# A change to a kernel

A Trainium2 kernel in raw Bass. Each change is traced through the code before it is run; then its result is given, and at the end why.

## The inputs

From the reference program:

~~~python
kernel_name = 'mk_macaron_d1_jaxref_r8_3e8491'
~~~

The reference program's inputs, by name, type and shape:

~~~text
L0_attn_x: float32 [8, 256, 256]
L0_attn_wq_idx: float32 [256, 2048]
L0_attn_wk_idx: float32 [256, 128]
L0_attn_w_iw: float32 [256, 16]
L0_attn_wq: float32 [256, 2048]
L0_attn_wk: float32 [256, 128]
L0_attn_wv: float32 [256, 128]
L0_attn_wo: float32 [2048, 256]
L0_ffn_gate_w: float32 [256, 8]
L0_ffn_w_gate: float32 [8, 256, 176]
L0_ffn_w_up: float32 [8, 256, 176]
L0_ffn_w_down: float32 [8, 176, 256]
L0_ffn_sw_gate: float32 [256, 352]
L0_ffn_sw_up: float32 [256, 352]
L0_ffn_sw_down: float32 [352, 256]
~~~

## The kernel

This version passes the check below. Parts that the changes do not touch are left out, as marked.

~~~python
import numpy as np
import concourse.bass as bass
import concourse.mybir as mybir
from collections import Counter
from contextlib import ExitStack
T = 2048
D = 256
NG = 4
GT = 512
NH = 16
NE = 8
HE = 176
NT = 39
BLOCK = 2432
PLACES = ([4608 + BLOCK * e for e in range(8)], [0, 2432, 4864, 8192, 10624, 13056, 16384, 18816])
ROOM = 2176
SPARE = NE * ROOM
BATCHES = (((0, 1), (2, 3)), ((0, 1), (2,), (3,)))
NEG = -1e30
MARK = -3e38
SCALE = float(128) ** -0.5
EPS = 1e-5
TILES = [(b, h, 384 * b + 128 * h, 128 * (h + 1)) for b in range(2) for h in range(2)]
def order():
    pend = []
    def bring(*names):
        return [("bring", q) for q in names]
    def split(eh, el, *names):
        return [("split", q, eh, el) for q in names]
    def norm(key, g, at, eng):
        return [(p, key, 4 * g, 4, at) for p in ("stats", "rough", "moments")] + [("centre", key, g, at, eng)]
    def part(n, q):
        return ("ex", n, q // 2, q % 2)
    def collect(n, *tiles):
        pend.extend(tiles)
        return [("collect", n, i) for i in tiles]
    def add(n, k):
        out = [("add", n, i) for i in pend[:k]]
        del pend[:k]
        return out
    def scatters(n, *groups):
        return [("scatter", n, i) for g in groups for i in range(4 * g, 4 * g + 4)]
    def shared(n, groups, fills):
# ... lines 44 to 69 left out
            yield from fills(j)
    def prefetch(n):
        return [("fetch", n, j) for j in range(4)]
    yield from [("load", "x0"), ("load", "ident"), ("load", "gw"), ("load", "iw"), ("load", "upper"), ("load", "row0")]
    yield from bring(("sh", 0, 0)) + [("load", "x1")] + bring(("sh", 0, 1))
    yield from [("load", "x2"), ("load", "x3"), ("blank", 0)]
    yield from norm("m0", 0, 0, "dve")
    yield from split("act", "dve", ("sh", 0, 0)) + [("gates",)]
    yield ("flip", "m0", 0, 6, 7)
    yield ("logits", 0, 0, 6)
    yield from split("act", "dve", ("sh", 0, 1)) + bring(("sh", 0, 2))
    yield from [(p, "m0", 4, 12, 4) for p in ("stats", "rough", "moments")] + [("centre", "m0", 1, 4, "act")]
    yield ("flip", "m0", 1, 4, 5)
    yield ("logits", 0, 1, 7)
    def fill1(s, late):
        if not late:
            if 1 <= s < 9:
                yield from split("act", "dve", part(0, 2 * s - 2), part(0, 2 * s - 1))
            if s < 8:
                yield from bring(part(0, 2 * s), part(0, 2 * s + 1))
        if (s, late) == (0, 0):
            yield from split("act", "dve", ("sh", 0, 2)) + [("centre", "m0", 2, 8, "act"), ("pick", 0, 0), ("sel", 0, 0)]
        elif (s, late) == (0, 1):
            yield ("centre", "m0", 3, 12, "act")
        elif (s, late) == (1, 0):
            yield from [("count", 0, 0, 6), ("place", 0, 0, 6)] + scatters(0, 0, 1)
        elif (s, late) == (1, 1):
            yield ("flip", "m0", 2, 6, 7)
        elif (s, late) == (2, 0):
            yield ("logits", 0, 2, 6)
        elif (s, late) == (2, 1):
            yield ("flip", "m0", 3, 6, 7)
        elif (s, late) == (3, 0):
            yield from [("logits", 0, 3, 6), ("pick", 0, 1), ("sel", 0, 1)]
        elif (s, late) == (4, 0):
            yield from [("count", 0, 1, 7), ("place", 0, 1, 7)] + scatters(0, 2, 3) + [("tables", 0)]
        elif (s, late) == (5, 0):
            yield from [("offs", 0, 6), ("zfill", 0)]
        elif (s, late) == (6, 0):
            yield ("slots", 0)
        elif (s, late) == (9, 1):
            yield from prefetch(0)
    yield from shared(0, [0, 2, 3], fill1)
    def fill2(j):
        if j == 3:
            yield ("choose", 0)
        names = [("sm", 0), ("sm", 1)] + [("wqi", k) for k in range(2, 8)]
        if j >= 6 and j % 4 == 2:
            i = (j - 6) // 4
            if i and i <= len(names):
                yield from split("pool", "pool", names[i - 1])
            if i < len(names):
                yield from bring(names[i])
    yield from sparse(0, fill2)
    def fill3(s, late):
        if not late:
            if s == 0:
                yield from collect(0, 0, 1, 2, 3)
            rest = [("wqi", 0), ("wqi", 1), ("sm", 2)]
            if s < 3:
                yield from bring(rest[s])
            if 1 <= s < 4:
                yield from split("act", "dve", rest[s - 1])
        elif s >= 2:
            yield from add(0, 1 if s < 4 else 2)
# ... lines 135 to 138 left out
    def weigh(name):
        return bring(name) + split("pool", "pool", name)
    def early(h):
        if h == 0:
            yield from collect(0, 4)
# ... lines 144 to 169 left out
    def begin_topk(g):
        left.extend((what, g, b, r) for b in range(2) for what, r in [("best", r) for r in range(4)] + [("mask", 0)])
        return [("causal", g, 0), ("causal", g, 1)]
    def drip(k):
        out = left[:k]
        del left[:k]
        return out
    nextq = [0]
    def ahead_to(U):
        while nextq[0] <= min(U, 63):
            yield ("q", nextq[0])
            nextq[0] += 1
# ... lines 182 to 202 left out
        at = lambda g: [(p, "m1", 4 * g, 4, 4 * g) for p in ("stats", "rough", "moments")]
# ... lines 204 to 209 left out
        elif U in (44, 45, 46):
# ... lines 211 to 306 left out
    def fill4(s, late):
# ... lines 308 to 311 left out
                yield from bring(part(1, 2 * s + 6), part(1, 2 * s + 7))
        if (s, late) == (0, 0):
            yield from norm("m1", 3, 12, "dve")
        elif (s, late) == (1, 0):
            yield ("flip", "m1", 3, 6, 7)
        elif (s, late) == (2, 0):
            yield from [("logits", 1, 3, 6), ("pick", 1, 2), ("sel", 1, 2)]
# ... lines 319 to 327 left out
    yield from sparse(1, lambda j: [("choose", 1)] if j == 3 else [])
    def fill5(s, late):
        if late:
            yield from collect(1, *range(4 * s, min(4 * s + 4, 16)))
            if s:
                yield from add(1, 4)
    yield from shared(1, [3], fill5)
    yield from add(1, 16)
def buffer(key, g):
    return {"m0": (0, 1, 2, 3), "a": (1, 1, 1, 1), "q": (4, 4, 4, 4), "m1": (1, 0, 1, 0)}[key][g]
def slot(key, g):
    return {"m0": (0, 1, 2, 3), "a": (0, 1, 1, 1), "q": (0, 0, 0, 1), "m1": (4, 5, 0, 1)}[key][g]
def turned(which, g):
    return "q" if which and g in (1, 2) else "a"
def task(st):
    n, g, i = st[1:4]
    return 3 * ((0, 3, 1, 2), (0, 1, 2, 3))[n][g] + i
# ... lines 345 to 373 left out
    n, at, whole = Counter(), {}, {}
    left = {}
    for st in stages:
        at[st] = dict(n)
# ... lines 378 to 403 left out
    def __init__(self, e):
        self.e, self.had = e, {}
    def wait_ge(self, sem, value):
        if value > self.had.get(sem.name, 0):
            self.e.wait_ge(sem, value)
            self.had[sem.name] = value
def macaron_kernel(nc, x, cst_in, row_in, gw_in, wsh_in, wex_in, wqi_in, ws_in, wiw_in, wq_in, wo_in, out):
# ... lines 411 to 415 left out
    ALU = mybir.AluOpType
    ACT = mybir.ActivationFunctionType
    AX = mybir.AxisListType
    stages = list(order())
    at, whole = tally(stages)
    ctx = ExitStack()
    with ctx:
        def sb(name, shape, dt=f32, stack=ctx):
            return stack.enter_context(nc.sbuf_tensor(name, shape, dt))
        def dram(name, shape, dt=f32):
            return nc.dram_tensor(name, shape, dt, kind="Internal").ap()
        def carve(arena, o, shape):
            v = arena[:, o:o + int(np.prod(shape))]
            if len(shape) == 2:
                v = v.rearrange("p (a b) -> p a b", b=shape[1])
            elif len(shape) == 3:
                v = v.rearrange("p (a b c) -> p a b c", b=shape[1], c=shape[2])
            return v
        def f(ap):
            return ap.bitcast(f32)
        X = sb("X", [128, 16, D])
        with ExitStack() as fs:
            XN23 = sb("XN23", [128, 2, 4, D], f32, fs)
        RT = sb("RT", [128, 7168], f32r)
        RR = sb("RR", [128, 24064], f32r)
        R1 = RR[:, 0:21504]
        stage = sb("stage", [128, 2, 768])
# ... lines 443 to 445 left out
        ident = sb("ident", [128, 128])
        onesb = sb("onesb", [128, 128], bf16)
        upperb = sb("upperb", [128, 128], bf16)
        SEL = sb("SEL", [128, 16, NE], bf16)
        TOT = sb("TOT", [128, 4, NE], bf16)
        XI = sb("XI", [128, 2, 16], u32)
        YI = sb("YI", [128, 2, 16], u32)
        OFF = sb("OFF", [1, NT], i32)
        ROWS = sb("ROWS", [1, NT], i32)
        CNTR = sb("CNTR", [1, NE], i32)
# ... lines 456 to 458 left out
        PA = sb("PA", [128, 2816])
        st6 = sb("st", [128, 16, 6])
        mv = sb("mv", [128, 16, 2])
        nt = sb("nt", [128, 16, 4])
        PS = [ctx.enter_context(nc.psum_tensor(f"ps{i}", [128, 512], f32)) for i in range(8)]
        XG = [dram(f"xg{n}", [SPARE + 128, D]) for n in range(2)]
        YD = [dram(f"yd{n}", [128 * NT, D]) for n in range(2)]
        XN = carve(PA, 0, (4, D))
# ... lines 467 to 480 left out
        class Work:
            def __init__(self, FA, RA):
                F = lambda o, *shape: carve(FA, o, shape)
                self.XS = [F(256 * k, D) for k in range(5)]
                self.YS = F(1280, 4, D)
                self.SM, self.TM = F(2304, 2, GT), F(3328, 2, GT)
                self.S, self.G = F(2304, 2, 176), F(2656, 2, 176)
                self.GA = F(0, 4, 2, D)
                self.GH, self.GL = carve(RA, 0, (3, GT)), carve(RA, 1536, (3, GT))
                self.XTH, self.XTL = carve(RA, 0, (3, D)), carve(RA, 768, (3, D))
                self.GTH, self.GTL = carve(RA, 1536, (2, D)), carve(RA, 2048, (2, D))
        with ExitStack() as fs:
            M0 = Work(sb("FA1", [128, 4352], f32, fs), sb("RA1", [128, 3072], f32r, fs))
        with ExitStack() as fs:
            A = lambda name, shape, dt=f32: sb(name, shape, dt, fs)
            SP = A("SP", [128, 2, 2, 384])
            W = [PA[:, 2048:2816], A("W", [128, 768])]
            PTH = R1[:, 16384:17152].rearrange("p (h n) -> p h n", h=2)
            PTL = R1[:, 17152:17920].rearrange("p (h n) -> p h n", h=2)
            OH, OL = R1[:, 17920:18432], R1[:, 18432:18944]
            QIH = R1[:, 18944:19200].rearrange("p (b n) -> p b n", b=2)
            QIL = R1[:, 19200:19456].rearrange("p (b n) -> p b n", b=2)
            QH = R1[:, 19456:20480].rearrange("p (r b n) -> p r b n", r=4, b=2)
            QL = R1[:, 20480:21504].rearrange("p (r b n) -> p r b n", r=4, b=2)
            QF = A("QF", [128, 4, 2, 128])
            KF = A("KF", [128, 2, 128])
            KH, KL = A("KH", [128, GT], f32r), A("KL", [128, GT], f32r)
            VH, VL = A("VH", [128, 4, 128], f32r), A("VL", [128, 4, 128], f32r)
            M8 = A("M8", [128, 4, 8])
            NB, SM, RC = (A(q, [128, 2, 4]) for q in ("NB", "SM", "RC"))
            KIH, KIL = A("KIH", [128, GT], f32r), A("KIL", [128, GT], f32r)
            R = A("R", [128, 2, 384])
            IW = A("IW", [128, 4, NH])
            I, IM = PA[:, 0:768], PA[:, 768:1536]
            KIF, QIF = carve(PA, 1536, (2, 128)), carve(PA, 1792, (2, 128))
        with ExitStack() as fs:
            M1 = Work(sb("FA", [128, 4352], f32, fs), sb("RA", [128, 3072], f32r, fs))
        MOE = [M0, M1]
        NORMED = [XN, xn, XN23[:, 0], XN23[:, 1], carve(stage[:].rearrange("p a b -> p (a b)"), 0, (4, D))]
        SLOTS = [(xh[:, k], xl[:, k]) for k in range(2)]
        SLOTS += [(carve(a_, o, (2, GT)), carve(a_, o + 1024, (2, GT)))
                  for a_, o in ((RT, 2048), (RT, 4096), (RT, 4608), (RR, 21504))]
        names = ["x0", "x1", "x2", "x3", "ident", "upper", "gw", "iwl", "row", "full0", "full1", "hi_act", "hi_pool",
                 "lo_dve", "lo_pool", "ones", "upperb", "blank", "rstd", "xn_dve", "xn_act", "xn_pool", "xt", "xh",
                 "ghi", "gates", "gate", "selected", "cnt", "xi", "cntr", "offc", "offp", "off", "yi", "shifted", "expd", "raised",
                 "weights", *(f"sct{g}" for g in range(4)), "zf",
# ... lines 527 to 532 left out
        S = {q: ctx.enter_context(nc.semaphore(f"s_{q}")) for q in names}
        block = ctx.enter_context(nc.Block())
        def weight(name):
            what, k = name[0], name[-1]
            if what == "sm":
                return ws_in[:, 256 * k:256 * k + 256], 256, (RR[:, 23552:24064] if k == 2 else
                                                              RT[:, 6144 + 512 * k:6656 + 512 * k])
            if what == "sh":
                return wsh_in[k], 768, (RR, RT)[name[1]][:, 1536 * k:1536 * k + 1536]
            if what == "ex":
                _, n, e, p = name
                w, o = (704, 0) if p == 0 else (512, 704)
                a = PLACES[n][e] + 2 * o
                return wex_in[e][:, o:o + w], w, RR[:, a:a + 2 * w]
            if what == "wqi":
                return wqi_in[k], 512, (RR[:, 21504 + 1024 * k:22528 + 1024 * k] if k < 2 else
                                        RT[:, 1024 * k - 2048:1024 * k - 1024])
            src, arena = {"wq": (wq_in, R1), "wo": (wo_in, R1[:, 8192:16384])}[what]
            return src[k], 512, arena[:, 1024 * k:1024 * k + 1024]
        stored = {st[1]: (st[3], at[st].get(("lo", st[3]), 0) + 1) for st in stages if st[0] == "split"}
        landed = {st[1]: at[st].get("bring", 0) for st in stages if st[0] == "bring"}
        by_place = {k: q for q, k in landed.items()}
        def lo_of(name):
            eng, value = stored[name]
            return S["lo_" + eng], value
        def fetches(n, j):
            k = j % 5
            return n * len(range(k, NT, 5)) + j // 5 + 1
        def stores(n, j):
            k = j % 4
            return n * len(range(k, NT, 4)) + j // 4 + 1
        def collects(n, i):
            return 4 * n + i // 4 + 1
        GU = [st for st in stages if st[0] == "gu"]
        FLIP = {st[1:3]: st for st in stages if st[0] == "flip"}
        LOGITS = {st[1:3]: st for st in stages if st[0] == "logits"}
        LAST = [[st for st in stages if st[0] == "count" and st[1] == m][-1] for m in range(2)]
        OFFS = [st for st in stages if st[0] == "offs"]
        PLACED = {(st[1], g): at[st].get("place", 0) + 1 for st in stages if st[0] == "place" for g in BATCHES[st[1]][st[2]]}
        CENTRED = {st[1:3]: (S["xn_" + st[4]], at[st].get(("xn", st[4]), 0) + 1) for st in stages if st[0] == "centre"}
        def drained(st, bank):
            return S[f"bank{bank}"], at[st].get(("bank", bank), 0) + 1
        def tm_done(c):
            if c < 0:
                return S["bank2"], 0
            return drained(GU[c], 2 + c % 2)
        def x_split(key, g):
            return [drained(FLIP[key, g], b) for b in FLIP[key, g][3:5]]
        def x_unread(key, g):
            if key == "m0":
                return S["gu"], 0
            if key == "a":
                return (S["gu"], (6, 24)[g]) if g < 2 else (S["qip"], 16 * g)
            if key == "q":
                return S["qp"], 16 * g
            return ((S["qip"], 64), (S["qip"], 64), (S["qp"], 48), (S["qp"], 64))[g]
        @block.tensor
        def _(e):
            t = Lane(e)
            regs = {}
            def three(o, pairs, first=True, last=True):
                seq = [q for lh, ll, rh, rl in pairs for q in ((lh, rh), (lh, rl), (ll, rh))]
                for i, (a, c) in enumerate(seq):
                    ins = e.matmul(o, a, c, start=first and i == 0, stop=last and i == len(seq) - 1,
                                   skip_group_check=True)
                return ins
            def plain(o, a, c, start=True, stop=True):
                return e.matmul(o, a, c, start=start, stop=stop, skip_group_check=True)
            def split_x(w, o, h, key, g):
                H, L = SLOTS[slot(key, g)]
                return [(w[:, o + 128 * dc:o + 128 * dc + 128], w[:, h + o + 128 * dc:h + o + 128 * dc + 128],
                         H[:, dc, :], L[:, dc, :]) for dc in range(2)]
            def narrow(bank, key, g, w, k):
                H, L = SLOTS[slot(key, g)]
                for i in range(4):
                    o, tok = 2 * k * i, slice(128 * i, 128 * i + 128)
                    for dc in range(2):
                        plain(PS[bank][:, o:o + 2 * k], H[:, dc, tok], w[:, dc, :], dc == 0, False)
                        ins = plain(PS[bank][:, o:o + k], L[:, dc, tok], w[:, dc, 0:k], False, dc == 1)
                return ins
            def products(bank, b, F, H, L, KXF, KXH, KXL):
                o, kb = PS[bank], slice(256 * b, 256 * b + 256)
                plain(o[:, 0:128], F[:, b, :], KXF[:, b, :])
                return three(o[:, 128:384], [(H[:, b, :], L[:, b, :], KXH[:, kb], KXL[:, kb])])
            for st in stages:
                kind, a, n = st[0], st[1:], at[st]
                def free(bank):
                    t.wait_ge(S[f"bank{bank}"], n.get(("bank", bank), 0))
                    if bank >= 4:
                        t.wait_ge(S["xres"], n.get("emptied", 0))
# ... lines 623 to 672 left out
                elif kind == "down":
# ... lines 674 to 676 left out
                    GH, GL = MOE[m].GH, MOE[m].GL
# ... lines 678 to 696 left out
                elif kind == "hidden":
# ... lines 698 to 707 left out
                    for dc in range(2):
                        H, L = (v[:, j % 3, 128 * dc:128 * dc + 128] for v in (MOE[m].XTH, MOE[m].XTL))
# ... lines 710 to 722 left out
                elif kind == "sink":
# ... lines 724 to 728 left out
                    for z in range(2):
                        H, L = (v[0:88, j % 2, 128 * z:128 * z + 128] for v in (MOE[m].GTH, MOE[m].GTL))
# ... lines 731 to 734 left out
                elif kind == "project":
# ... lines 736 to 741 left out
                    H, L = SLOTS[slot(key, g)]
# ... lines 743 to 780 left out
                elif kind == "l":
# ... lines 782 to 787 left out
                    F, H, L = (QF[:, h % 4], QH[:, h % 4], QL[:, h % 4]) if g < 2 else (QIF, QIH, QIL)
# ... lines 789 to 791 left out
                elif kind == "scores":
                    U = a[0]
# ... lines 794 to 803 left out
                elif kind == "flip_p":
                    U = a[0]
# ... lines 806 to 813 left out
                elif kind == "pv":
                    U = a[0]
# ... lines 816 to 826 left out
                elif kind == "wo":
                    U = a[0]
# ... lines 829 to 848 left out
        def _(e):
            t = Lane(e)
            def copy(o, i):
                return e.activation(o, i, ACT.Copy)
            for st in stages:
                kind, a, n = st[0], st[1:], at[st]
                if kind == "flip":
                    key, g = a[0:2]
                    t.wait_ge(*x_unread(key, g))
                    for dc, bank in enumerate(a[2:4]):
                        t.wait_ge(S["xt"], 2 * n.get("flip", 0) + 1 + dc)
                        copy(SLOTS[slot(key, g)][0][:, dc, :], PS[bank][:, :]).then_inc(S["xh"], 1)
                elif kind == "gates":
                    t.wait_ge(S["gw"], 16)
                    copy(gws[:, :, 0:NE], gw).then_inc(S["ghi"], 1)
                    t.wait_ge(S["iwl"], 16)
                    copy(wiws[:, :, 0:NH], wiw).then_inc(S["ghi"], 1)
                elif kind == "centre" and a[3] == "act":
                    key, g, o, _ = a
                    t.wait_ge(S["rstd"], n["moments"])
                    t.wait_ge(S["xt"], n.get(("flipped", buffer(key, g)), 0))
                    if key == "a":
                        t.wait_ge(S["sct1"], 128)
                    elif key == "q":
                        t.wait_ge(S["lo_pool"], n[("lo", "pool")])
                    elif (key, g) == ("m1", 1):
                        t.wait_ge(S["bias"], 16)
# ... lines 876 to 882 left out
                elif kind == "split" and a[1] == "act":
                    name = a[0]
                    _, w, dst = weight(name)
                    p = landed[name]
                    t.wait_ge(S[f"full{p % 2}"], 16 * (p // 2 + 1))
                    if name[0] in ("wqi", "sm"):
                        t.wait_ge(S["sink"], NT)
                    elif name[0] == "ex" and name[1] == 1:
                        t.wait_ge(S["y"], 64)
                    copy(dst[:, 0:w], stage[:, p % 2, 0:w]).then_inc(S["hi_act"], 1)
                elif kind == "choose":
                    t.wait_ge(S["shifted"], a[0] + 1)
                    e.activation(EX, EX, ACT.Exp).then_inc(S["expd"], 1)
                    e.activation(m2, m2, ACT.Exp).then_inc(S["raised"], 1)
                elif kind == "gu":
# ... lines 898 to 901 left out
                    t.wait_ge(S["sink"], n.get("sink", 0))
                    e.activation(MOE[m].SM[:, s % 2, :], PS[s % 2][:, :], ACT.Silu).then_inc(S[f"bank{s % 2}"], 1)
                elif kind == "gh":
                    m, g, i = a
                    s, c = task(st), n.get("gh", 0)
                    t.wait_ge(*tm_done(c))
                    t.wait_ge(S["down"], c - 2)
                    copy(MOE[m].GH[:, s % 3, :], MOE[m].TM[:, s % 2, :]).then_inc(S["gh"], 1)
                elif kind == "turn_x":
                    m, j = a
# ... lines 912 to 914 left out
                    if j == 0:
                        t.wait_ge(S["down"], n["down"])
                    copy(MOE[m].XTH[:, j % 3, :], PS[j % 2][:, 0:256]).then_inc(S["xth"], 1)
                elif kind == "hidden":
                    m, j = a
# ... lines 920 to 922 left out
                    if j == 0:
                        t.wait_ge(*tm_done(n["gu"] - 1))
                    e.activation(MOE[m].S[:, j % 2, :], PS[2 + j % 2][:, 0:176], ACT.Silu).then_inc(S["sil"], 1)
                elif kind == "turn_g":
                    m, j = a
                    c = NT * m + j
                    t.wait_ge(S["tg"], c + 1)
                    t.wait_ge(S["sink"], c - 1)
                    copy(MOE[m].GTH[0:88, j % 2, :], PS[4 + j % 2][0:88, 0:256]).then_inc(S["gth"], 1)
                elif kind == "sink" and a[1] % 2 == 0:
                    m, j = a
                    t.wait_ge(S["sink"], NT * m + j + 1)
                    t.wait_ge(S[f"yst{j % 4}"], 16 * (stores(m, j) - 1))
                    copy(MOE[m].YS[:, j % 4, :], PS[6][:, 0:256]).then_inc(S["bank6"], 1)
                elif kind == "attention":
                    t.wait_ge(S["down"], n["down"])
# ... lines 939 to 943 left out
                elif kind == "project":
                    which, g = a
                    c = n.get("project", 0)
                    XF, XH = ((KIF, KIH), (KF, KH))[which]
# ... lines 948 to 961 left out
                elif kind in ("qi", "q"):
                    if kind == "qi":
# ... lines 964 to 966 left out
                        if g < 2:
                            F, H = QF[:, h % 4], QH[:, h % 4]
                            t.wait_ge(S["lgp"], 2 * (c - 3))
                        else:
                            F, H = QIF, QIH
                            t.wait_ge(S["lgp"], 2 * c)
                    else:
                        c = a[0]
                        h = c % 16
                        F, H = QF[:, h % 4], QH[:, h % 4]
# ... lines 977 to 990 left out
                elif kind == "scores":
                    U = a[0]
# ... lines 993 to 1001 left out
                elif kind == "flip_p":
                    U = a[0]
# ... lines 1004 to 1007 left out
                elif kind == "pv":
                    U = a[0]
# ... lines 1010 to 1013 left out
        def _(e):
# ... lines 1015 to 1017 left out
            def then(ins):
                own[0] += 1
                ins.then_inc(S["dve"], 1)
                return own[0]
            def after(value):
                t.wait_ge(S["dve"], value)
            def tt(o, p, q, alu):
                return e.tensor_tensor(o, p, q, alu)
            def ts(o, i, p, q, o1, o2=ALU.bypass):
                return e.tensor_scalar(o, i, p, q, o1, o2) if q is not None else e.tensor_scalar(o, i, p, None, o1)
            for st in stages:
                kind, a, n = st[0], st[1:], at[st]
                def x_ready(key, g):
                    if key == "m0":
                        t.wait_ge(S[f"x{g}"], 16)
                    else:
                        t.wait_ge(S["xres"], whole[0 if key == "a" else "a", g])
# ... lines 1035 to 1077 left out
                elif kind == "centre" and a[3] == "dve":
                    key, g, o, _ = a
                    t.wait_ge(S["rstd"], n["moments"])
                    t.wait_ge(S["xt"], n.get(("flipped", buffer(key, g)), 0))
                    if key == "a":
# ... lines 1083 to 1089 left out
                elif kind == "split" and a[2] == "dve":
                    name = a[0]
                    _, w, dst = weight(name)
                    p = landed[name]
                    t.wait_ge(S["hi_" + a[1]], n.get(("hi", a[1]), 0) + 1)
                    tt(dst[:, w:2 * w], stage[:, p % 2, 0:w], f(dst[:, 0:w]),
                       ALU.subtract).then_inc(S["lo_dve"], 1)
                elif kind == "flip":
                    key, g = a[0:2]
                    H, L = SLOTS[slot(key, g)]
                    for dc, bank in enumerate(a[2:4]):
                        t.wait_ge(S["xh"], 2 * n.get("flip", 0) + 1 + dc)
                        tt(L[:, dc, :], PS[bank][:, :], f(H[:, dc, :]), ALU.subtract).then_inc(S[f"bank{bank}"], 1)
                elif kind == "logits":
                    m, g, bank = a
                    t.wait_ge(S["gate"], n.get("logits", 0) + 1)
                    if m:
                        t.wait_ge(S["lgp"], 128)
                        t.wait_ge(S["bias"], 16)
                        t.wait_ge(S["weights"], 1)
                    two = PS[bank][:, 0:64].rearrange("p (t k e) -> p t k e", k=2, e=NE)
                    t.wait_ge(S["dve"], own[0])
                    c = then(e.tensor_copy(LG[:, 4 * g:4 * g + 4, :], two[:, :, 0, :]))
                    after(c)
                    tt(LG[:, 4 * g:4 * g + 4, :], LG[:, 4 * g:4 * g + 4, :], two[:, :, 1, :], ALU.add).then_inc(
                        S[f"bank{bank}"], 1)
                elif kind in ("pick", "sel"):
# ... lines 1117 to 1122 left out
                    for g in groups:
                        b = LOGITS[m, g]
                        t.wait_ge(*drained(b, b[3]))
                    t.wait_ge(S["row"], 16 * (m + 1))
                    after(own[0])
                    for src, top, one in ((LG, m1, O1),) if kind == "pick" else ((MS, m2, O2),):
# ... lines 1129 to 1325 left out
                elif kind == "project":
                    which, g = a
                    c = n.get("project", 0)
                    XH, XL = ((KIH, KIL), (KH, KL))[which]
# ... lines 1330 to 1351 left out
                elif kind in ("qi", "q"):
                    if kind == "qi":
                        g, h = a
                        H, L = (QH[:, h % 4], QL[:, h % 4]) if g < 2 else (QIH, QIL)
                        t.wait_ge(S["qih"], 16 * g + h + 1)
                    else:
                        H, L = QH[:, a[0] % 4], QL[:, a[0] % 4]
# ... lines 1359 to 1405 left out
                elif kind == "scores":
                    U = a[0]
# ... lines 1408 to 1421 left out
                elif kind == "scale":
                    U = a[0]
# ... lines 1424 to 1427 left out
                elif kind == "flip_p":
                    U = a[0]
# ... lines 1430 to 1433 left out
                elif kind == "pv":
                    U = a[0]
                    t.wait_ge(S["oh"], U + 1)
                    tt(OL, PS[5][:, :], f(OH), ALU.subtract).then_inc(S["bank5"], 1)
                elif kind == "wo" and a[0] % 16 >= 14:
                    U = a[0]
# ... lines 1440 to 1446 left out
        def _(e):
            t = Lane(e)
            own = [0]
            def then(ins):
                own[0] += 1
                ins.then_inc(S["pool"], 1)
                t.wait_ge(S["pool"], own[0])
            def gather(dst, src, idx):
                return e.indirect_dma_start(out=dst, out_offset=None, in_=src,
                                            in_offset=bass.IndirectOffsetOnAxis(ap=idx, axis=0))
            for st in stages:
                kind, a, n = st[0], st[1:], at[st]
                if kind == "blank":
                    m = a[0]
                    if m == 0:
                        e.memset(onesb[:], 1.0).then_inc(S["ones"], 1)
                    else:
                        t.wait_ge(S["y"], 64)
                    e.memset(MOE[m].XS[4], 0.0).then_inc(S["blank"], 1)
                elif kind == "centre" and a[3] == "pool":
                    key, g, o, _ = a
                    t.wait_ge(S["rstd"], n["moments"])
                    t.wait_ge(S["xt"], n.get(("flipped", buffer(key, g)), 0))
                    for i in range(4):
# ... lines 1471 to 1473 left out
                elif kind == "split":
                    name, eh, el = a
                    _, w, dst = weight(name)
                    p = landed[name]
                    if eh == "pool":
                        t.wait_ge(S[f"full{p % 2}"], 16 * (p // 2 + 1))
                        if name[0] in ("sm", "wqi"):
                            t.wait_ge(S["gu"], 18)
                            for g in range(4):
                                t.wait_ge(S[f"sct{g}"], 128)
                        elif name[0] == "sh":
                            t.wait_ge(S["lgp"], 128)
                        elif name[0] == "ex":
                            t.wait_ge(S["qp"], 64)
                        e.tensor_copy(dst[:, 0:w], stage[:, p % 2, 0:w]).then_inc(S["hi_pool"], 1)
                    if el == "pool":
                        t.wait_ge(S["hi_" + eh], n.get(("hi", eh), 0) + 1)
                        e.tensor_tensor(dst[:, w:2 * w], stage[:, p % 2, 0:w], f(dst[:, 0:w]),
                                        ALU.subtract).then_inc(S["lo_pool"], 1)
                elif kind == "scatter":
                    m, i = a
# ... lines 1495 to 1501 left out
                elif kind == "collect":
                    m, i = a
                    k = i % 4
                    for b in range(4):
                        t.wait_ge(S[f"yst{b}"], 16 * (m + 1) * len(range(b, NT, 4)))
                    t.wait_ge(S["yi"], m + 1)
                    t.wait_ge(S["sink"], NT * (m + 1))
                    if i >= 4:
                        t.wait_ge(S["xres"], at["add", m, i - 4]["xres"] + 2)
                    for r in range(2):
                        gather(MOE[m].GA[:, k, r, :], YD[m], YI[:, r, i:i + 1]).then_inc(S[f"ga{k}{r}"], 16)
                elif kind == "attention":
                    t.wait_ge(S["down"], n["down"])
# ... lines 1515 to 1525 left out
                elif kind == "scale":
                    U = a[0]
# ... lines 1528 to 1536 left out
        def _(e):
# ... lines 1538 to 1547 left out
            for st in stages:
                kind, a, n = st[0], st[1:], at[st]
                if kind == "load":
                    dst, src, sem = loads[a[0]]
                    if a[0] == "row1":
                        t.wait_ge(S["lgp"], 128)
                        t.wait_ge(*drained(("scores", 47), 1))
                        t.wait_ge(*drained(("scores", 47), 2))
                    e.dma_start(dst, src).then_inc(S[sem], 16)
                elif kind == "bring":
                    src, w, _ = weight(a[0])
                    p = n.get("bring", 0)
                    if p >= 2:
                        t.wait_ge(*lo_of(by_place[p - 2]))
                    if a[0] == ("sh", 1, 0):
                        t.wait_ge(S["xt"], 2 * at[FLIP["q", 2]]["flip"] + 2)
                    e.dma_start(stage[:, p % 2, 0:w], src).then_inc(S[f"full{p % 2}"], 16)
                elif kind == "zfill":
                    m = a[0]
                    t.wait_ge(S["blank"], m + 1)
                    c = LAST[m]
                    t.wait_ge(*drained(c, c[3]))
                    for x_ in range(NE):
                        row = e.value_load(CNTR[0:1, x_:x_ + 1], min_val=0, max_val=SPARE - 128)
                        e.dma_start(XG[m][bass.ds(row, 128), :], MOE[m].XS[4]).then_inc(S["zf"], 16)
                    e.dma_start(XG[m][SPARE:SPARE + 128, :], MOE[m].XS[4]).then_inc(S["zf"], 16)
                elif kind == "fetch":
                    m, j = a
                    for g in range(4):
                        t.wait_ge(S[f"sct{g}"], 128 * (m + 1))
                    t.wait_ge(S["zf"], 144 * (m + 1))
                    t.wait_ge(*drained(OFFS[m], OFFS[m][2]))
                    if j >= 5:
                        t.wait_ge(S["tx"], NT * m + j - 4)
                    row = e.value_load(ROWS[0:1, j:j + 1], min_val=0, max_val=SPARE)
                    e.dma_start(MOE[m].XS[j % 5], XG[m][bass.ds(row, 128), :]).then_inc(S[f"xs{j % 5}"], 16)
                elif kind == "sink":
                    m, j = a
                    t.wait_ge(*drained(st, 6 + j % 2))
                    e.dma_start(YD[m][128 * j:128 * j + 128, :], MOE[m].YS[:, j % 4, :]).then_inc(S[f"yst{j % 4}"], 16)
                if kind in ("down", "add") and st[1] == 1:
                    g = st[2] if kind == "down" else st[2] // 4
# ... lines 1590 to 1595 left out
def kernel(**inputs):
# ... lines 1597 to 1601 left out
    def halves(w):
        return w.reshape(2, 128, w.shape[1]).transpose(1, 0, 2)
    def shared(w):
        w = _np.concatenate([w, _np.zeros((D, 32), w.dtype)], axis=1)
        return halves(w).reshape(128, 2, 3, 128).transpose(2, 0, 1, 3).reshape(3, 128, 256)
    down = _np.concatenate([a["ffn_sw_down"], _np.zeros((32, D), a["ffn_sw_down"].dtype)], axis=0).reshape(3, 128, D)
    wsh = _np.concatenate([shared(a["ffn_sw_gate"]), shared(a["ffn_sw_up"]), down], axis=2)
    def by_pairs(w):
        return halves(w).reshape(128, 2, 8, 2, 128).transpose(2, 0, 3, 1, 4).reshape(8, 128, 512)
# ... lines 1611 to 1616 left out
    row = _np.concatenate([less.reshape(64), ROOM * _np.arange(NE), NE - _np.arange(NE), _np.diff(PLACES[0]), [0],
                           _np.diff(PLACES[1]), [0], _np.zeros(24)])
    row = _np.broadcast_to(row, (128, 120)).copy()
# ... lines 1620 to 1636 left out
    for name in arrays:
        arrays[name] = _np.ascontiguousarray(arrays[name])
        args.append(nc.dram_tensor(name, arrays[name].shape, _mybir.dt.from_np(arrays[name].dtype),
                                   kind="ExternalInput").ap())
    args.append(nc.dram_tensor("out_0", (T, D), _mybir.dt.float32, kind="ExternalOutput").ap())
# ... lines 1642 to 1645 left out
~~~

## The check

Each version is built for the chip and then run in the instruction-level simulator with its race detector on. The run must end, and the outputs must be finite and agree with the reference within bounds. A version can fail by a data race, a semaphore race, a deadlock, NaN or inf, wrong values, a read of memory that it has not written, or a refusal by the build. The simulator fills memory that was never written with NaN and refuses most reads of bytes that still belong to an earlier tile. The race detector takes semaphore waits and drains, with what follows from them, as order. Queue order serves between TensorE's matmuls and transposes, except in the row-tile case below; on another engine it does not order a compute instruction's write after an earlier compute instruction's read, whatever the distance. It also counts as data races, when nothing orders them, two engines on one PSUM bank and 32-partition quadrant, reads included; two matmuls from different row tiles of one tiling mode into one bank and quadrant; and two Pool instructions in which different Q7 cores both read or both write the same 16 partitions, the cores being counted from each operand's start partition. A wait on an engine's compute instruction covers its earlier compute instructions. Most reads of SBUF or PSUM bytes last written under another tensor's name are refused, padding included.

## Change 1, to the kernel above

~~~diff
--- before.py
+++ after.py
@@ -70,42 +70,42 @@
             yield from fills(j)
     def prefetch(n):
         return [("fetch", n, j) for j in range(4)]
-    yield from [("load", "x0"), ("load", "ident"), ("load", "gw"), ("load", "iw"), ("load", "upper"), ("load", "row0")]
-    yield from bring(("sh", 0, 0)) + [("load", "x1")] + bring(("sh", 0, 1))
-    yield from [("load", "x2"), ("load", "x3"), ("blank", 0)]
-    yield from norm("m0", 0, 0, "dve")
-    yield from split("act", "dve", ("sh", 0, 0)) + [("gates",)]
-    yield ("flip", "m0", 0, 6, 7)
-    yield ("logits", 0, 0, 6)
-    yield from split("act", "dve", ("sh", 0, 1)) + bring(("sh", 0, 2))
-    yield from [(p, "m0", 4, 12, 4) for p in ("stats", "rough", "moments")] + [("centre", "m0", 1, 4, "act")]
-    yield ("flip", "m0", 1, 4, 5)
-    yield ("logits", 0, 1, 7)
+    parts = [part(0, q) for q in range(16)]
+    yield from [("load", "x0"), ("load", "ident"), ("load", "gw"), ("load", "x1"), ("load", "iw")]
+    yield from bring(("sh", 0, 0)) + [("load", "x2"), ("load", "upper"), ("load", "row0"), ("load", "x3")]
+    yield from bring(("sh", 0, 1), ("sh", 0, 2), *parts) + [("blank", 0)]
+    yield from [("gates",)]
+    yield from [(p, "m0", 4 * g, 4, 4 * g) for g in (0, 1) for p in ("stats",)]
+    yield from [("rough", "m0", 0, 8, 0), ("moments", "m0", 0, 8, 0), ("centre", "m0", 0, 0, "act")]
+    yield from split("act", "dve", ("sh", 0, 0)) + [("centre", "m0", 1, 4, "act"), ("stats", "m0", 8, 4, 8)]
+    yield from [("flip", "m0", 0, 6, 7), ("flip", "m0", 1, 4, 5), ("logits", 0, 0, 6), ("logits", 0, 1, 7)]
+    yield from split("act", "pool", ("sh", 0, 1))
+    yield from [("stats", "m0", 12, 4, 12), ("pick", 0, 0), ("sel", 0, 0)]
     def fill1(s, late):
         if not late:
-            if 1 <= s < 9:
-                yield from split("act", "dve", part(0, 2 * s - 2), part(0, 2 * s - 1))
-            if s < 8:
-                yield from bring(part(0, 2 * s), part(0, 2 * s + 1))
+            yield from split("act", "pool" if s < 3 else "dve", *([("sh", 0, 2)] + parts[:1] if s == 0 else
+                                                                  parts[2 * s - 1:2 * s + 1] if s < 8 else parts[15:][s - 8:]))
         if (s, late) == (0, 0):
-            yield from split("act", "dve", ("sh", 0, 2)) + [("centre", "m0", 2, 8, "act"), ("pick", 0, 0), ("sel", 0, 0)]
+            yield ("count", 0, 0, 4)
+            yield from [("rough", "m0", 8, 8, 8), ("moments", "m0", 8, 8, 8)]
+            yield from [("place", 0, 0, 4)]
         elif (s, late) == (0, 1):
-            yield ("centre", "m0", 3, 12, "act")
+            yield from [("centre", "m0", 2, 8, "act"), ("centre", "m0", 3, 12, "act")]
         elif (s, late) == (1, 0):
-            yield from [("count", 0, 0, 6), ("place", 0, 0, 6)] + scatters(0, 0, 1)
+            yield ("flip", "m0", 2, 6, 7)
         elif (s, late) == (1, 1):
-            yield ("flip", "m0", 2, 6, 7)
+            yield ("logits", 0, 2, 6)
         elif (s, late) == (2, 0):
-            yield ("logits", 0, 2, 6)
+            yield from scatters(0, 0, 1)
         elif (s, late) == (2, 1):
             yield ("flip", "m0", 3, 6, 7)
-        elif (s, late) == (3, 0):
+        elif (s, late) == (3, 1):
             yield from [("logits", 0, 3, 6), ("pick", 0, 1), ("sel", 0, 1)]
-        elif (s, late) == (4, 0):
+        elif (s, late) == (4, 1):
             yield from [("count", 0, 1, 7), ("place", 0, 1, 7)] + scatters(0, 2, 3) + [("tables", 0)]
-        elif (s, late) == (5, 0):
+        elif (s, late) == (5, 1):
             yield from [("offs", 0, 6), ("zfill", 0)]
-        elif (s, late) == (6, 0):
+        elif (s, late) == (7, 0):
             yield ("slots", 0)
         elif (s, late) == (9, 1):
             yield from prefetch(0)
@@ -312,7 +312,7 @@
                 yield from bring(part(1, 2 * s + 6), part(1, 2 * s + 7))
         if (s, late) == (0, 0):
             yield from norm("m1", 3, 12, "dve")
-        elif (s, late) == (1, 0):
+        elif (s, late) == (1, 1):
             yield ("flip", "m1", 3, 6, 7)
         elif (s, late) == (2, 0):
             yield from [("logits", 1, 3, 6), ("pick", 1, 2), ("sel", 1, 2)]
@@ -481,6 +481,7 @@
         class Work:
             def __init__(self, FA, RA):
                 F = lambda o, *shape: carve(FA, o, shape)
+                self.XF = F(0, 2304)
                 self.XS = [F(256 * k, D) for k in range(5)]
                 self.YS = F(1280, 4, D)
                 self.SM, self.TM = F(2304, 2, GT), F(3328, 2, GT)
@@ -516,11 +517,12 @@
         with ExitStack() as fs:
             M1 = Work(sb("FA", [128, 4352], f32, fs), sb("RA", [128, 3072], f32r, fs))
         MOE = [M0, M1]
+        SHELF = [stage[:, 0, :], stage[:, 1, :], M0.XF[:, 0:768], M0.XF[:, 768:1536]]
         NORMED = [XN, xn, XN23[:, 0], XN23[:, 1], carve(stage[:].rearrange("p a b -> p (a b)"), 0, (4, D))]
         SLOTS = [(xh[:, k], xl[:, k]) for k in range(2)]
         SLOTS += [(carve(a_, o, (2, GT)), carve(a_, o + 1024, (2, GT)))
                   for a_, o in ((RT, 2048), (RT, 4096), (RT, 4608), (RR, 21504))]
-        names = ["x0", "x1", "x2", "x3", "ident", "upper", "gw", "iwl", "row", "full0", "full1", "hi_act", "hi_pool",
+        names = ["x0", "x1", "x2", "x3", "ident", "upper", "gw", "iwl", "row", "full0", "full1", "full2", "full3", "hi_act", "hi_pool",
                  "lo_dve", "lo_pool", "ones", "upperb", "blank", "rstd", "xn_dve", "xn_act", "xn_pool", "xt", "xh",
                  "ghi", "gates", "gate", "selected", "cnt", "xi", "cntr", "offc", "offp", "off", "yi", "shifted", "expd", "raised",
                  "weights", *(f"sct{g}" for g in range(4)), "zf",
@@ -550,8 +552,14 @@
             src, arena = {"wq": (wq_in, R1), "wo": (wo_in, R1[:, 8192:16384])}[what]
             return src[k], 512, arena[:, 1024 * k:1024 * k + 1024]
         stored = {st[1]: (st[3], at[st].get(("lo", st[3]), 0) + 1) for st in stages if st[0] == "split"}
-        landed = {st[1]: at[st].get("bring", 0) for st in stages if st[0] == "bring"}
-        by_place = {k: q for q, k in landed.items()}
+        landed, held, used = {}, {}, Counter()
+        for st in stages:
+            if st[0] == "bring":
+                early = st[1][0] in ("sh", "ex") and st[1][1] == 0
+                k = len(landed) % (4 if early else 2)
+                landed[st[1]] = (k, used[k] + 1, held.get(k))
+                used[k] += 1
+                held[k] = st[1]
         def lo_of(name):
             eng, value = stored[name]
             return S["lo_" + eng], value
@@ -563,6 +571,10 @@
             return n * len(range(k, NT, 4)) + j // 4 + 1
         def collects(n, i):
             return 4 * n + i // 4 + 1
+        def room(name, w):
+            return SHELF[landed[name][0]][:, 0:w]
+        def arrived(name):
+            return S[f"full{landed[name][0]}"], 16 * landed[name][1]
         GU = [st for st in stages if st[0] == "gu"]
         FLIP = {st[1:3]: st for st in stages if st[0] == "flip"}
         LOGITS = {st[1:3]: st for st in stages if st[0] == "logits"}
@@ -883,13 +895,12 @@
                 elif kind == "split" and a[1] == "act":
                     name = a[0]
                     _, w, dst = weight(name)
-                    p = landed[name]
-                    t.wait_ge(S[f"full{p % 2}"], 16 * (p // 2 + 1))
+                    t.wait_ge(*arrived(name))
                     if name[0] in ("wqi", "sm"):
                         t.wait_ge(S["sink"], NT)
                     elif name[0] == "ex" and name[1] == 1:
                         t.wait_ge(S["y"], 64)
-                    copy(dst[:, 0:w], stage[:, p % 2, 0:w]).then_inc(S["hi_act"], 1)
+                    copy(dst[:, 0:w], room(name, w)).then_inc(S["hi_act"], 1)
                 elif kind == "choose":
                     t.wait_ge(S["shifted"], a[0] + 1)
                     e.activation(EX, EX, ACT.Exp).then_inc(S["expd"], 1)
@@ -1090,9 +1101,8 @@
                 elif kind == "split" and a[2] == "dve":
                     name = a[0]
                     _, w, dst = weight(name)
-                    p = landed[name]
                     t.wait_ge(S["hi_" + a[1]], n.get(("hi", a[1]), 0) + 1)
-                    tt(dst[:, w:2 * w], stage[:, p % 2, 0:w], f(dst[:, 0:w]),
+                    tt(dst[:, w:2 * w], room(name, w), f(dst[:, 0:w]),
                        ALU.subtract).then_inc(S["lo_dve"], 1)
                 elif kind == "flip":
                     key, g = a[0:2]
@@ -1462,7 +1472,7 @@
                         e.memset(onesb[:], 1.0).then_inc(S["ones"], 1)
                     else:
                         t.wait_ge(S["y"], 64)
-                    e.memset(MOE[m].XS[4], 0.0).then_inc(S["blank"], 1)
+                    e.memset(MOE[m].YS[:, 3, :], 0.0).then_inc(S["blank"], 1)
                 elif kind == "centre" and a[3] == "pool":
                     key, g, o, _ = a
                     t.wait_ge(S["rstd"], n["moments"])
@@ -1474,9 +1484,8 @@
                 elif kind == "split":
                     name, eh, el = a
                     _, w, dst = weight(name)
-                    p = landed[name]
                     if eh == "pool":
-                        t.wait_ge(S[f"full{p % 2}"], 16 * (p // 2 + 1))
+                        t.wait_ge(*arrived(name))
                         if name[0] in ("sm", "wqi"):
                             t.wait_ge(S["gu"], 18)
                             for g in range(4):
@@ -1485,10 +1494,10 @@
                             t.wait_ge(S["lgp"], 128)
                         elif name[0] == "ex":
                             t.wait_ge(S["qp"], 64)
-                        e.tensor_copy(dst[:, 0:w], stage[:, p % 2, 0:w]).then_inc(S["hi_pool"], 1)
+                        e.tensor_copy(dst[:, 0:w], room(name, w)).then_inc(S["hi_pool"], 1)
                     if el == "pool":
                         t.wait_ge(S["hi_" + eh], n.get(("hi", eh), 0) + 1)
-                        e.tensor_tensor(dst[:, w:2 * w], stage[:, p % 2, 0:w], f(dst[:, 0:w]),
+                        e.tensor_tensor(dst[:, w:2 * w], room(name, w), f(dst[:, 0:w]),
                                         ALU.subtract).then_inc(S["lo_pool"], 1)
                 elif kind == "scatter":
                     m, i = a
@@ -1556,12 +1565,12 @@
                     e.dma_start(dst, src).then_inc(S[sem], 16)
                 elif kind == "bring":
                     src, w, _ = weight(a[0])
-                    p = n.get("bring", 0)
-                    if p >= 2:
-                        t.wait_ge(*lo_of(by_place[p - 2]))
+                    k, _, earlier = landed[a[0]]
+                    if earlier:
+                        t.wait_ge(*lo_of(earlier))
                     if a[0] == ("sh", 1, 0):
                         t.wait_ge(S["xt"], 2 * at[FLIP["q", 2]]["flip"] + 2)
-                    e.dma_start(stage[:, p % 2, 0:w], src).then_inc(S[f"full{p % 2}"], 16)
+                    e.dma_start(room(a[0], w), src).then_inc(S[f"full{k}"], 16)
                 elif kind == "zfill":
                     m = a[0]
                     t.wait_ge(S["blank"], m + 1)
@@ -1569,8 +1578,8 @@
                     t.wait_ge(*drained(c, c[3]))
                     for x_ in range(NE):
                         row = e.value_load(CNTR[0:1, x_:x_ + 1], min_val=0, max_val=SPARE - 128)
-                        e.dma_start(XG[m][bass.ds(row, 128), :], MOE[m].XS[4]).then_inc(S["zf"], 16)
-                    e.dma_start(XG[m][SPARE:SPARE + 128, :], MOE[m].XS[4]).then_inc(S["zf"], 16)
+                        e.dma_start(XG[m][bass.ds(row, 128), :], MOE[m].YS[:, 3, :]).then_inc(S["zf"], 16)
+                    e.dma_start(XG[m][SPARE:SPARE + 128, :], MOE[m].YS[:, 3, :]).then_inc(S["zf"], 16)
                 elif kind == "fetch":
                     m, j = a
                     for g in range(4):
~~~

### Trace

1. The diff, hunk by hunk.
- `order()` opening: all 19 early brings (`sh` 0..2, 16 `parts`) move to the front of the sync queue; stats, centre and flip stages are regrouped; several `lo` splits move to pool; `count`/`place` (0,0) use bank 4; `scatters(0,0,1)` moves to (2,0).
- `fill4`: `("flip","m1",3,6,7)` moves from (1,0) to (1,1).
- `Work.XF`: a new view of `FA[0:2304]`.
- `SHELF`: four landing buffers, two in `stage`, two in `M0.XF[0:768]` and `[768:1536]`; semaphores `full2`, `full3`.
- `landed` becomes (shelf, use number, earlier tenant); helpers `room`, `arrived`.
- ACT, DVE and pool `split`: read `room(name, w)`; those that make the `hi` wait `arrived(name)`.
- `blank` and `zfill`: the zero source moves from `XS[4]` to `YS[:, 3, :]`.
- `bring`: waits `lo_of(earlier)`, writes `room`, increments `full{k}`.

2. Shelf numbering. `k = len(landed) % 4` for early names gives `sh0`→0, `sh1`→1, `sh2`→2, `parts[q]`→(q+3)%4. So `parts[0]`→3, `parts[1]`→0, `parts[12]`→3, `parts[15]`→2. The 20th bring, `("sm",0)`, has `len(landed)` 19 and k = 1, with earlier tenant `parts[14]` ((14+3)%4 = 1). `("sm", 0)` is not in `("sh","ex")`, so it stays in `stage`. Each bring waits on the `lo` of the earlier tenant, which follows that tenant's `hi`, so one DMA is in flight per `full{k}` and `16 * landed[name][1]` is met only by the intended DMA.

3. Is every part split once? s=0 splits `sh2` and `parts[0]`; s=1 splits `parts[1:3]`; s=7 splits `parts[13:15]`; s=8 splits `parts[15]`; s≥9 gives an empty list. `stored` therefore has every key that `lo_of` asks for. Pool `lo` covers `sh1`, `sh2`, `parts[0..4]`; its operands `dst`, `room` and `f(dst)` are all SBUF, which GpSimd may touch.

4. Can the sync queue block for ever? All loads (`x0..x3`, `upper`, `row0`) stand before the first waiting bring, `parts[1]`, which needs `lo_dve` of `sh0`. The pool queue runs `blank`, `lo` of `sh1`, `sh2`, `parts[0..2]`, then at (2,0) `lo` of `parts[3]`, `parts[4]`, then the scatters. Every `lo` that a bring needs depends only on earlier brings and on stages listed earlier. The last bring, `parts[15]`, needs `lo` of `parts[11]` at s=6; on ACT, `hi` of `parts[15]` stands at s=8. `zfill` at (5,1) sits behind those brings on sync; its consumer `fetch` is on sync as well. No cycle appears in the printed lines; `shared` and `tally` are partly left out.

5. Shelves 2 and 3 inside `FA1`. In fp32 columns, shelf 2 is 0..767 and shelf 3 is 768..1535. Writes are `w` = 768 for `sh2`, 704 for even parts, 512 for odd parts. Shelf 3 holds `parts[0,4,8,12]`, all w = 704, columns 768..1471. The new zero source `YS[:, 3, :]` is 1280 + 768 = 2048..2303, clear of both shelves. `SM` starts at 2304, also clear. `XF` is carved from the same tensor `FA1`, so no read crosses a tensor name.

6. Do the first fetches overwrite a shelf still being read? `prefetch(0)` at (9,1) writes `XS[0..3]`, columns 0..1023, over shelf 2 and the front of shelf 3. The last tenant of shelf 3 is `parts[12]` (split at s=6), of shelf 2 `parts[15]` (split at s=8, columns 0..511, read by ACT `hi` and DVE `lo`). The fetch waits are `sct{g}`, `zf`, and `drained(OFFS[m], OFFS[m][2])`. `offs` is now at (5,1), before s=6 on every queue. Scatters wait at (2,0) and (4,1). Sync itself has waited `lo_of` of `parts[8..11]` only: the brings of `parts[12..15]` wait on tenants four places back. `lo_dve` of `parts[11]` is the latest DVE point sync has observed, and the wait covers DVE instructions up to it. The `lo` of `parts[12]` comes directly after it on DVE and is not covered; neither is `parts[15]`. The brings of `("sm",0)` and `("sm",1)` come later, in `fill2`, and wait on tenants of shelves 1 and 0. So `e.dma_start(MOE[m].XS[j % 5], ...)` for j=0 writes columns 0..255 with no printed wait after the reads `room(parts[15], 512)` on ACT and DVE. The whole `fetch` and `zfill` branches are printed, so no hidden wait sits there. This is an unordered write after read.

7. Could `zf` close step 6? `zf` follows `blank` and `drained(LAST[0])`, the `count` at (4,1), earlier than s=6. It adds nothing for the reads on ACT and DVE. The fetch of j=3 (768..1023) likewise overlaps `parts[12]` without order.

8. The zero source. `zfill` reads `YS[:, 3, :]` after `blank`. The next writer of `YS[:, 3]` is the DVE side of `sink` j=3, which follows PE `sink`, which follows `fetch`, which waited `zf` ≥ 144(m+1). That closes by the chain. ACT `sink` j=0 writes `YS[:, 0]` (1280..1535) over shelf 3; it follows the fetch chain and the weight waits of `hidden`, which are left out. For m=1 the memset keeps `t.wait_ge(S["y"], 64)`; `M1` overlays the attention tiles, and whether columns 2048..2303 are free at that point rests on left-out lines. `XS[4]` is now first written by fetch j=4 before any read.

9. Reordered front stages. `rough`/`moments` over 8 tiles follow their `stats` on the list; `centre` waits `rstd` ≥ `n["moments"]`, which is 1 for groups 0, 1 and 2 for groups 2, 3. `("count",0,0,4)` takes bank 4 after `flip` g=1; `free(bank)` waits `bank4` for its count. Pool `lo` of `sh1`, `sh2` write `RR`, read by PE through `lo_of`, in left-out lines. `scatters(0,0,1)` reads `NORMED` 0 and 1; the new `lo_pool` increments raise `n[("lo","pool")]` through `tally`. The moved `m1` flip at (1,1) still precedes its `logits` at (2,0). Space does not grow.

10. Weighing. The overlap of step 6 lacks an ordering on every schedule: the reads of `parts[12]`, `parts[15]` against the prefetch writes into `XS[0..3]`. No deadlock, unwritten read or build refusal shows ahead of it. The forecast is a data race at the first `fetch` of `prefetch(0)`.

Verdict before the run: it fails with a data race (chance of passing: 10 in 100).

### Result

The version failed with a data race.

~~~text
RaceCondition: Single-core race (core 0)
WRITE(FA1) without proper synchronization with prior op READ(FA1) which is DVE instruction #177, but this WRITE is only synchronized with DVE instructions through #159. The current op is SDMA packets on HWDGE queue of SP (qSPDynamicHW) engines 0,1,2,3,4,5,6,7,8,9,10,11,12,13,14,15 (#37 on engine 0).
Prior Instruction I-14340 : DVE TensorTensor wait:S[s_hi_act]>=19 out=[dt.float32r@RR_set+23552:[[24064, 128], [1, 512]]] in=[dt.float32@FA1_set:[[4352, 128], [1, 512]], dt.float32@RR_set+23040:[[24064, 128], [1, 512]]] op=AluOpType.subtract  update:S[s_lo_dve]++1
Current Instruction I-19339 :  SP DMACopy out=[dt.float32@FA1_set:[[4352, 128], [1, 256]], R64[SP_bcreg0_lo:SP_bcreg0_hi]] in=[dt.float32@xg0_set:R[SP_tmp_19337][[256, 128], [1, 256]], R64[SP_bcreg0_lo:SP_bcreg0_hi]] queue=qSPDynamicHW mode=Copy oob_is_err=True cce_op=AluOpType.bypass single_packet=False ant_dge_precooked=True  update:S[s_xs0]+=16
~~~

## Trying a fix

Step 6 found it: DVE #177, hi_act 19, reads parts[15] from FA1 columns 0..511 into RR 23040/23552; the xs0 fetch writes 0..255, synchronized only through DVE #159. Waiting in `fetch` for the last tenants of shelves 2 and 3 also mends j=3 against parts[12].

~~~diff
--- before.py
+++ after.py
@@ -1587,4 +1587,6 @@
                     t.wait_ge(S["zf"], 144 * (m + 1))
                     t.wait_ge(*drained(OFFS[m], OFFS[m][2]))
+                    for k in (3, 2):
+                        t.wait_ge(*lo_of(held[k]))
                     if j >= 5:
                         t.wait_ge(S["tx"], NT * m + j - 4)
~~~

`held` ends with parts[12] on shelf 3 and parts[15] on shelf 2, `lo_dve` 9 and 12. Each `lo` follows its ACT read and its landing DMA, so both are ordered before the fetches. The splits stand before `prefetch(0)`, so no cycle arises and no space is added. The remaining risk is a fault hidden behind this one, likely in left-out lines or at the moved zero source of m=1. Chance of passing: 77 in 100.

The patched version passed the check.

The run confirms the missing wait; the patched version was not run on a chip. The patch cures the fault and keeps the four shelves, giving up any fetch of `prefetch(0)` before the last split. The `k` = 3 wait is redundant beside `k` = 2, since one `lo_dve` count covers both, but harmless. "into RR 23040/23552" is false: 23040 is read, only 23552 written. The moved flips, bank 4 and the zero source passed together; no run tested them alone.

## Why change 1 failed

The rule, from the Trainium skill's "Trainium Architecture — The Big Picture": engines are ordered only through semaphores, so the writer must be ordered after the last readers, by a wait of its own or through others. The waits on `sct{g}`, `zf` and `drained(OFFS[m], ...)` all belong to stages up to (5,1), while the last split stands at s=8. In the earlier kernel the same fetch was safe because brings landed only in `stage`. A chip would be exposed too (not run): token rows could overwrite the weight before it is split.

The trace in hindsight. Step 6 decided it, naming the reported pair. Its further overlap, fetch j=3 over `parts[12]` (step 7), was not reported; the patched version's waits cover it.

Step 6, "waited `lo_of` of `parts[8..11]` only": sync waited on `sh0`..`sh2` and `parts[0..11]`; `parts[11]` is the last. Step 8, "`XS[4]` is now first written by fetch j=4": columns 1024..1279 lie in shelf 3, written and read first for `parts[0,4,8,12]`, another overlap that the waits cover.

Steps 4, 8 and 9 rested on left-out lines (`shared`, `tally`, DVE `sink`); the patched version keeps those lines and settles the deadlock and m=1 memset doubts for the simulator.

To carry over. When a change lands DMA data in columns that a later phase uses under another view, list every later writer of those columns and check that a wait, direct or through other waits, orders it after every read of the last tenant. A ring that waits only on the earlier tenant of each slot leaves its last tenants uncovered, unless another wait orders the later writer after them.
